# A change to a kernel

A Trainium2 kernel in raw Bass. Each change is traced through the code before it is run; then its result is given, and at the end why.

## The inputs

From the reference program:

~~~python
kernel_name = 'mk_gnn_ffn_d1_gnn_r8_2a9615'
~~~

The reference program's inputs, by name, type and shape:

~~~text
x: float32 [1250, 1024]
src: int32 [20000]
dst: int32 [20000]
edge_type_8: int32 [20000]
L0_gnn_weight: float32 [8, 1024, 1024]
L0_gnn_root: float32 [1024, 1024]
L0_gnn_bias: float32 [1024]
L0_gnn_w_gate: float32 [2048, 1024]
L0_gnn_b_gate: float32 [1024]
L0_ffn_weight: float32 [1024, 1024]
L0_ffn_gamma: float32 [1024]
L0_ffn_beta: float32 [1024]
~~~

## The kernel

This version passes the check below. Parts that the changes do not touch are left out, as marked.

~~~python
import contextlib
from contextlib import ExitStack
import concourse.bass as bass
from concourse import mybir
F32, F32R = mybir.dt.float32, mybir.dt.float32r
F16, BF16, I32 = mybir.dt.float16, mybir.dt.bfloat16, mybir.dt.int32
ALU = mybir.AluOpType
ACT = mybir.ActivationFunctionType
AX = mybir.AxisListType
P = 128
N, D, R, E = 1250, 1024, 8, 20000
TP = 125
NT = N // TP
KT = D // P
H = 512
NH = D // H
EC = E // TP
PAIRS = (E + NT * (2 * P - 1)) // (2 * P)
CH = 2 * PAIRS
AHEAD = 4
GS = 2 * AHEAD
CHX = CH + GS
STG = 4
NB = 5
LN_EPS = 1e-5
MAGIC = 1.5 * 2.0 ** 23
assert PAIRS % AHEAD == 0 and EC % NB == 0
def build(nc, x, src, dst, etype, wall, bias, bgate, wffn, gamma, beta, out):
    ctx = ExitStack()
    with ctx:
        def sb(name, shape, dt):
            return ctx.enter_context(nc.sbuf_tensor(name, shape, dt))
        def sem(name):
            return ctx.enter_context(nc.semaphore(name))
        y_dram = [nc.dram_tensor(f"y_dram{j}", [R * N, H], F32, kind="Internal").ap() for j in range(NH)]
        rz_dram = nc.dram_tensor("rz_dram", [2 * NH * N, H], F32, kind="Internal").ap()
        agg_dram = nc.dram_tensor("agg_dram", [N, H], F32, kind="Internal").ap()
        inv_dram = nc.dram_tensor("inv_dram", [P * NT * R, 1], F32, kind="Internal").ap()
        tern_dram = nc.dram_tensor("tern_dram", [KT * P, D], BF16, kind="Internal").ap()
        y2_dram = nc.dram_tensor("y2_dram", [N, D], F32, kind="Internal").ap()
        xn_dram = nc.dram_tensor("xn_dram", [N, D], F32, kind="Internal").ap()
        xt_hi = sb("xt_hi", [P, KT, N], F32R)
        xt_lo = sb("xt_lo", [P, KT, N], F32R)
        w_hi = sb("w_hi", [P, 2, KT, H], F32R)
        w_lo = sb("w_lo", [P, 2, KT, H], F32R)
        w_stage = sb("w_stage", [P, STG, H], F32)
        agg = sb("agg", [P, NT, H], F32)
# ... lines 48 to 65 left out
        def bank(name):
            return ctx.enter_context(nc.psum_tensor(name, [P, H], F32))
# ... lines 68 to 74 left out
        MB = len(mb)
        big = agg[:, :, :].rearrange("p t c -> p (t c)")
        gbig = gath[:, :, :].rearrange("p s c -> p (s c)")
        T = [big[:, i * D:(i + 1) * D] for i in range(5)]
        G = [gbig[:, i * D:(i + 1) * D] for i in range(3)]
        EV = evict[:, :, :].rearrange("p s c -> p (s c)")
        X0, X1 = extra[:, 0:D], extra[:, D:2 * D]
        gslot = [gath[:, i, :] for i in range(6)] + [extra[:, i * H:(i + 1) * H] for i in range(2)]
        U_left = [extra[:, i * H:(i + 1) * H] for i in (2, 3, 0, 1)]
        s_const = sem("s_const")
        s_x = [sem(f"s_x{t}") for t in range(NT)]
        s_dve = sem("s_dve")
        xl_ready = sem("xl_ready")
        tr_ready = sem("tr_ready")
        tr_hi = sem("tr_hi")
        tr_lo = sem("tr_lo")
# ... lines 91 to 93 left out
        oh_tile = sem("oh_tile")
        rank_ready = sem("rank_ready")
        rank_used = sem("rank_used")
        s_wf = [sem("s_wf0"), sem("s_wf1")]
        wf_used = sem("wf_used")
        tern_ready = sem("tern_ready")
        tern_t = sem("tern_t")
        tern_c = sem("tern_c")
        tern_st = [sem("tern_st0"), sem("tern_st1")]
        part_in = sem("part_in")
        part_out = sem("part_out")
        w_landed = [sem(f"w_landed{i}") for i in range(STG)]
        w_first = [sem(f"w_first{k}") for k in range(KT)]
        w_hi_done = sem("w_hi_done")
        w_lo_done = sem("w_lo_done")
        y_ready = sem("y_ready")
        y_free = sem("y_free")
        y_stored = [sem("y_stored0"), sem("y_stored1")]
        oh_ready = sem("oh_ready")
        oh_used = sem("oh_used")
        eq_ready = sem("eq_ready")
        idx_ready = sem("idx_ready")
        s_inv = sem("s_inv")
        scratch_free = sem("scratch_free")
        agg_set = sem("agg_set")
        agg_out = sem("agg_out")
        icopy = sem("icopy")
        icopy_seen = sem("icopy_seen")
        g_landed = [sem(f"g_landed{i}") for i in range(GS)]
        gw_landed = [sem(f"gw_landed{i}") for i in range(GS)]
        msg_hi_done = sem("msg_hi_done")
        msg_lo_done = sem("msg_lo_done")
        agg_mm = sem("agg_mm")
        agg_added = sem("agg_added")
        root_added = sem("root_added")
        ul_in = sem("ul_in")
# ... lines 130 to 134 left out
        a_in = [sem("a_in0"), sem("a_in1")]
        x_in = [sem("x_in0"), sem("x_in1")]
        z_in = [sem("z_in0"), sem("z_in1")]
        y2_out = [sem("y2_out0"), sem("y2_out1")]
        xn_out = [sem("xn_out0"), sem("xn_out1")]
        s_nm = sem("s_nm")
        th_done = sem("th_done")
        xl2_ready = sem("xl2_ready")
        base_step = sem('base_step')
        base_ready = sem("base_ready")
        s_bc = sem("s_bc")
        gate_ready = [sem("gate_ready0"), sem("gate_ready1")]
        gate_taken = sem("gate_taken")
        y2_ready = sem("y2_ready")
# ... lines 149 to 153 left out
        s_tern = sem("s_tern")
# ... lines 155 to 165 left out
        C16 = NT * EC
        cumT, cumI = big[:, 0:C16], big[:, C16:2 * C16]
        rankV = big[0:TP, 2 * C16:3 * C16]
        g16 = gbig[0:TP, :].bitcast(BF16)
        oh_t, low_tri, ones_b = g16[:, 0:C16], g16[:, C16:C16 + 128], g16[:, C16 + 128:C16 + 256]
        G2b = T[2]
        tern_out = [T[3].bitcast(BF16)[:, q * D:(q + 1) * D] for q in range(2)]
        big16 = big[0:TP, :].bitcast(F16)
        w_all = idx_all[:, 1, :].bitcast(F32)
        OHW = NB * (P + 2 * CH + CH + TP + 3 + NT * R)
        def batch_slot(s):
            at, res = s * OHW, []
            for w in (P, 2 * CH, CH, TP + 3, NT * R):
                res.append(big16[:, at:at + NB * w].rearrange("p (c w) -> p c w", c=NB))
                at += NB * w
            return res
        batches = [batch_slot(0), batch_slot(1)]
        tern_v = [gbig.bitcast(BF16)[:, i * D:(i + 1) * D] for i in range(6)] + \
                 [T[4].bitcast(BF16)[:, i * D:(i + 1) * D] for i in range(2)]
        tern_w = [q.bitcast(BF16).rearrange("p (o k c) -> p o k c", o=KT // 2, k=KT) for q in (big[:, D:3 * D], gbig[:, 0:2 * D])]
        WS = w_stage[:, :, :].rearrange("p s c -> p (s c)")
        A = [G[0], G[1]]
        Xx = [G[2], T[0]]
        Rr = [T[1], T[2]]
        Zz = [T[3], T[4]]
        Xn = [WS[:, 0:D], WS[:, D:2 * D]]
        Xe = [Xn[0], Xn[1], Xx[0]]
        Ze = [Zz[0], Zz[1], Xx[1]]
        E_ORDER = [NT - 2, NT - 1] + list(range(NT - 2))
        exb, evb = extra[:, :].bitcast(BF16), EV.bitcast(BF16)
        Qb = [exb[:, 0:D], exb[:, D:2 * D], exb[:, 2 * D:3 * D]]
        qT = [q[:, 0:KT * TP].rearrange("p (k n) -> p k n", k=KT) for q in (exb[:, 3 * D:4 * D], evb[:, 0:D])]
        XA = T + G + [X0, X1]
        TRANSPOSE_AT = {(0, 1): 1, (1, 5): 2, (2, 3): 3, (3, 3): 4, (4, 5): 5, (5, 1): 6, (5, 5): 7, (6, 1): 8, (6, 5): 9}
        LN_GROUPS = ((0, 2), (2, 5), (5, NT))
        first_stage = [w_stage[:, 2, :], w_stage[:, 3, :], evict[:, 0, :], evict[:, 1, :]] + [w_stage[:, k, :] for k in range(STG)]
        cntt, capt, base, delta_t, cap_i, tmp10 = (sm[:, 10 * i:10 * i + 10] for i in range(6))
        one_rstd = capt
        smc = lambda i: sm[:, 60 + i:61 + i]
        nmean = amax
# ... lines 206 to 211 left out
        outscale, gms = smc(2), smc(3)
        rows = lambda ap, t: ap[t * TP:(t + 1) * TP, :]
        rz_v = rz_dram.rearrange("(u n) c -> n u c", u=2 * NH)
        f = lambda ap: ap.bitcast(F32)
        pairs_b1 = [0] + [2 if m % 4 == 3 and m < 32 else 1 for m in range(1, 4 * NT - 3)] + [0] * 3
        pairs_c1 = [0] * 2 + [3, 2] * (NT - 1)
        pairs_c2 = [3, 2] * (NT - 2) + [3] + [0] * 3
        assert 2 * sum(pairs_b1) == PAIRS and sum(pairs_c1) + sum(pairs_c2) == PAIRS
        LOOPS = (
            (0, 1, 2, None, None),
# ... lines 222 to 225 left out
        ROOT_R = 17
        def stored(u):
            return (u - 1 if isinstance(u, int) and u > ROOT_R else u) * NT
        def loop(eng, iters):
            return eng.Fori(0, iters) if iters > 1 else contextlib.nullcontext(0)
        def sorts(n, s, m):
            return n == 2 and s * NT + m < EC // NB // 2
        block = ctx.enter_context(nc.Block())
        def with_pairs(n, s, m):
            pairs = LOOPS[n][3]
            if pairs is None:
                return []
            at = sum(pairs[:s * NT + m])
            return range(at, at + pairs[s * NT + m])
        def with_chunks(n, s, m):
            pairs = with_pairs(n, s, m)
            if not pairs:
                return []
            first, last = 2 * pairs[0], 2 * (pairs[-1] + 1)
            if LOOPS[n][4] == 1:
                if len(pairs) == 2:
                    first -= 1
                elif last < 2 * sum(LOOPS[n][3]):
                    last -= 1
            return range(first, last)
        def places(count):
            return PLACES.get(count, [KT - 1 - (count - 1 - q) * 6 // count for q in range(count)])
        PLACES = {5: (2, 3, 5, 6, 7)}
        def before(n):
            return sum(lp[1] * sum(lp[3]) for lp in LOOPS[:n] if lp[3] and lp[4] == LOOPS[n][4])
        def lo_half(dve, n0, t):
            for h in range(2):
                dve.wait_ge(tr_hi, n0 + h + 1)
                dst3 = (xt_lo[:, 4 * h:4 * h + 4, t * TP:(t + 1) * TP])
                hi3 = f(xt_hi[:, 4 * h:4 * h + 4, t * TP:(t + 1) * TP])
                dve.tensor_tensor(dst3, tb[h][:, 0:4 * TP].rearrange("p (k n) -> p k n", k=4), hi3,
                                  ALU.subtract).then_inc(tr_lo, 1)
        @block.sync
        def _(sp):
            def load_w(g, k):
                sp.dma_start(w_stage[:, k % STG, :], wall[g * P:(g + 1) * P, :]).then_inc(w_landed[k % STG], 16)
            def load_x(t):
                sp.dma_start(XA[t][0:TP, :], rows(x, t)).then_inc(s_x[t], 16)
            def load_first(k):
                if k >= 6:
                    sp.wait_ge(w_lo_done, k - 5)
                sp.dma_start(first_stage[k], wall[k * P:(k + 1) * P, :]).then_inc(w_first[k], 16)
            for t in range(2):
# ... lines 274 to 283 left out
            for n, (first, iters, units, _, half) in enumerate(LOOPS):
                table, t0 = ((y_dram[0], 0), (y_dram[1], 8), (rz_dram, 16))[0 if first < 8 else 1 if first < 16 else 2]
                with loop(sp, iters) as i:
                    for s in range(units):
                        u = i * units + (first + s)
                        for m in range(NT):
                            if m < KT:
                                sp.wait_ge(w_lo_done, u * KT + (KT + m - STG + 1))
                                sp.dma_start(w_stage[:, m % STG, :], wall[bass.ds(u * (KT * P) + (KT + m) * P, P), :]
                                             ).then_inc(w_landed[m % STG], 16)
                            if n == 0 and s == 0 and m == 7:
                                sp.wait_ge(tr_lo, 2 * NT)
                                for a, t in ((src, ei[0]), (dst, ei[1]), (etype, ex[11].bitcast(I32))):
# ... lines 297 to 301 left out
                            if (n, s, m) == (5, 0, 4):
                                sp.wait_ge(u_summed, 16)
                                for t in range(2):
                                    sp.dma_start(U_left[t][0:TP, :], rz_dram[t * TP:(t + 1) * TP, :]).then_inc(ul_in, 16)
                            if (n, s) == (5, 1) and m >= 6:
                                sp.wait_ge(w_lo_done, 21 * KT + m - 6 - STG + 1)
                                load_w(21 * KT + m - 6, m - 6)
                            if (n, s, m) == (5, 1, 8):
                                sp.wait_ge(agg_added, 2 * PAIRS + MB)
                                for t in (2, 3):
                                    sp.dma_start(U_left[t][0:TP, :], rz_dram[t * TP:(t + 1) * TP, :]).then_inc(ul2_in, 16)
                                sp.dma_start(rz_dram[N:2 * N, :].rearrange("(t p) c -> p t c", p=TP), agg[0:TP, :, :]
                                             ).then_inc(ur_out, 16)
                            if n == 1 and s == 1 and m < KT:
                                sp.wait_ge(tern_c, m + 1)
                                sp.dma_start(tern_dram[m * P:(m + 1) * P, :], tern_out[m % 2]
                                             ).then_inc(tern_st[m % 2], 16)
            for k in range(STG, KT):
                sp.wait_ge(w_lo_done, 21 * KT + k - STG + 1)
                load_w(21 * KT + k, k)
            def load_u(t):
                sp.dma_start(A[t % 2][0:TP, :].rearrange("p (u c) -> p u c", u=2), rz_v[t * TP:(t + 1) * TP, 0:2, :]
                             ).then_inc(a_in[t % 2], 16)
            sp.wait_ge(ur_out, 16)
            for t in range(NT + 2):
                s = t % 2
                if t < NT:
                    if t >= 2:
                        sp.wait_ge(base_ready, t - 1)
                        load_u(t)
                        sp.wait_ge(y2_ready, 2 * (t - 1))
                    elif t == 1:
                        sp.wait_ge(th_done, 2)
                        sp.wait_ge(tr_ready, 2 * NT + 4)
                    sp.dma_start(Xx[s][0:TP, :], rows(x, t)).then_inc(x_in[s], 16)
                if 2 <= t < NT:
                    sp.wait_ge(y2_ready, 2 * (t - 1))
                    sp.dma_start(rows(y2_dram, t - 2), Zz[s][0:TP, :]).then_inc(y2_out[s], 16)
                    sp.wait_ge(y2_out[s], 16 * (t // 2))
                    sp.wait_ge(n_ready, t - 1)
                if t < NT:
                    sp.dma_start(Zz[s][0:TP, :].rearrange("p (u c) -> p u c", u=2), rz_v[t * TP:(t + 1) * TP, 2:4, :]
                                 ).then_inc(z_in[s], 16)
                if 2 <= t < NT:
                    sp.wait_ge(xn_ready, t - 1)
                    sp.dma_start(rows(xn_dram, t - 2), Xn[s][0:TP, :]).then_inc(xn_out[s], 16)
            def load_y(v):
                if v >= 3:
                    sp.wait_ge(o_out[v % 3], 16 * (v // 3))
                sp.dma_start(Ze[v % 3][0:TP, :], rows(y2_dram, E_ORDER[v])).then_inc(ze_in[v % 3], 16)
            ternary = tern_dram.rearrange("(o p) c -> p o c", p=P)
            sp.wait_ge(base_ready, NT)
            sp.wait_ge(xl2_ready, NT)
            sp.dma_start(tern_w[1].rearrange("p o k c -> p o (k c)"), ternary[:, 4:8, :]).then_inc(s_tern, 16)
            sp.wait_ge(y2_ready, 2 * NT)
            for q in range(2):
                sp.wait_ge(y2_out[q], 16 * (NT // 2 - 1))
                sp.wait_ge(xn_out[q], 16 * (NT // 2 - 1))
            sp.dma_start(Xe[2][0:TP, :], rows(xn_dram, E_ORDER[2])).then_inc(xe_in[2], 16)
            sp.dma_start(tern_w[0].rearrange("p o k c -> p o (k c)"), ternary[:, 0:4, :]).then_inc(s_tern, 16)
            load_y(2)
            for v in range(NT):
                sp.wait_ge(f_done, 2 * (v + 1))
                sp.dma_start(rows(out, E_ORDER[v]), Ze[v % 3][0:TP, :]).then_inc(o_out[v % 3], 16)
                if v + 3 < NT:
                    load_y(v + 3)
# ... lines 368 to 370 left out
        def _(pe):
            def transpose_tile(src_tile, n0):
                for h in range(2):
                    if n0 + h >= 2:
                        pe.wait_ge(tr_lo, n0 + h - 1)
                    for q in range(4):
                        ins = pe.transpose(tb[h][:, q * TP:(q + 1) * TP],
                                           src_tile[0:TP, (4 * h + q) * P:(4 * h + q + 1) * P], ident[0:TP, 0:TP])
                    ins.then_inc(tr_ready, 1)
            def transpose_u(t):
                for h, part in enumerate((U_left[t][0:TP, :], agg[0:TP, t, :])):
                    pe.wait_ge(tr_lo, 2 * NT + 2 * t + h - 1)
                    for q in range(4):
                        ins = pe.transpose(tb[h][:, q * TP:(q + 1) * TP], part[:, q * P:(q + 1) * P], ident[0:TP, 0:TP])
                    ins.then_inc(tr_ready, 1)
            def ranks():
                w2 = 2 * EC
                pe.wait_ge(s_const, 7)
                pe.wait_ge(oh_tile, 1)
                for q in range(NT // 2):
                    for n, tri, m in ((2 * q, ones_b, P), (2 * q + 1, low_tri, TP)):
                        if n >= 2:
                            pe.wait_ge(rank_used, n - 1)
                        pe.matmul(ab[n % 2][0:m, 0:w2], tri[:, 0:m], oh_t[:, q * w2:(q + 1) * w2], start=True, stop=True
                                  ).then_inc(rank_ready, 1)
            def chunk(c, e, pair, b):
                pe.wait_ge(msg_lo_done, c + 1)
                if e == 0:
                    pe.wait_ge(agg_added, pair + 1)
                pe.matmul(mb[b][0:TP, :], onehot[:, e, 0:TP], msg_hi[:, e, :], start=e == 0, stop=False)
                pe.matmul(mb[b][0:TP, :], onehot[:, e, 0:TP], msg_lo[:, e, :], start=False, stop=e == 1
                          ).then_inc(agg_mm, 1)
            def sort_batch(b, s):
                ohl, rhs, _, ohlow, oh80 = batches[s]
                pe.wait_ge(oh_ready, b + 1)
                for c in range(NB):
                    end = c == NB - 1
                    pe.matmul(perm_b[:, 0:2 * CH], ohl[:, c, :], rhs[:, c, :], start=False, stop=end, skip_group_check=True)
                    ins = pe.matmul(cnt_b[0:TP, 0:NT * R], ohlow[:, c, 0:TP], oh80[:, c, :], start=False, stop=end,
                                    skip_group_check=True)
                ins.then_inc(oh_used, 1)
            def products(bank_j, s, k, m):
                xh, xl = xt_hi[:, k, m * TP:(m + 1) * TP], xt_lo[:, k, m * TP:(m + 1) * TP]
                o = bank_j[0:TP, :]
                pe.matmul(o, xh, w_hi[:, s, k, :], start=k == 0, stop=False)
                pe.matmul(o, xh, w_lo[:, s, k, :], start=False, stop=False)
                return pe.matmul(o, xl, w_hi[:, s, k, :], start=False, stop=k == KT - 1)
            pe.wait_ge(s_const, 5)
            for n, (first, iters, units, pairs, half) in enumerate(LOOPS):
                with loop(pe, iters) as i:
                    for s in range(units):
                        for m in range(NT):
# ... lines 423 to 440 left out
                            for k in range(KT):
                                if m == 0:
                                    pe.wait_ge(w_lo_done, u * KT + (k + 1))
                                ins = products(yb[m % 2], s % 2, k, m)
                                if k == KT - 1:
                                    ins.then_inc(y_ready, 1)
                                for c in gaps.get(k, []):
                                    chunk(*c)
                                if n == 0 and s == 0 and (m, k) in TRANSPOSE_AT:
                                    t = TRANSPOSE_AT[m, k]
                                    pe.wait_ge(xl_ready, t + 1)
                                    transpose_tile(XA[t], 2 * t)
                            if n == 0 and (s, m) == (1, 3):
                                ranks()
                            if n == 1 and s == 1 and m < KT:
                                pe.wait_ge(tern_ready, m + 1)
                                if m >= 2:
# ... lines 458 to 461 left out
                                ins.then_inc(tern_t, 1)
                            if n == 1 and (s, m) == (1, NT - 1):
                                z = idx_all[:, :, :].rearrange("p a c -> p (a c)").bitcast(F16)
                                pe.matmul(perm_b[:, 0:2 * CH], z[:, 0:P], z[:, 0:2 * CH], start=True, stop=True)
                                pe.matmul(cnt_b[0:TP, 0:NT * R], z[:, 0:TP], z[:, 0:NT * R], start=True, stop=True)
                            if sorts(n, s, m):
                                sort_batch(i * (EC // NB // 2) + (s * NT + m), m % 2)
                            if (n, s) == (5, 1) and m in (7, 8):
                                pe.wait_ge(ul_in, 32)
                                pe.wait_ge(agg_added, 2 * PAIRS + MB)
                                transpose_u(m - 7)
            def gate(t, j):
                pe.wait_ge(tr_lo, 2 * NT + 2 * (t + 1))
                if t >= 2:
                    pe.wait_ge(gate_taken, 2 * (t - 2) + j + 1)
                for k in range(KT):
                    if t == 0:
                        pe.wait_ge(w_lo_done, (20 + j) * KT + k + 1)
                    ins = products(gb[t % 2][j], j, k, t)
                ins.then_inc(gate_ready[j], 1)
            def transpose_a(t):
                pe.wait_ge(a_in[t % 2], 16 * (t // 2))
                transpose_tile(A[t % 2], 2 * NT + 2 * t)
            pe.wait_ge(y_free, stored(20) + 2)
            pe.wait_ge(ul2_in, 32)
            for t in (2, 3):
                transpose_u(t)
            for t, j in ((0, 0), (1, 0), (0, 1), (1, 1)):
                gate(t, j)
            for t in range(2, NT):
                gate(t, 0)
                if 2 < t < NT - 1:
                    transpose_a(t + 1)
                gate(t, 1)
            def transpose_q(t):
                pe.wait_ge(q_ready, t + 1)
                if t >= 2:
                    pe.wait_ge(qt_done, t - 1)
                else:
                    pe.wait_ge(tr_lo, 4 * NT)
                tbb = tb[t % 2][:, :].bitcast(BF16)
                for k in range(KT):
                    ins = pe.transpose(tbb[:, k * P:k * P + TP], Qb[t % 3][0:TP, k * P:(k + 1) * P], ident_b[0:TP, 0:TP])
                ins.then_inc(qt_ready, 1)
# ... lines 506 to 521 left out
        def _(act):
            def tr_half(n, t, h):
                act.wait_ge(tr_ready, n + 1)
                act.activation(xt_hi[:, 4 * h:4 * h + 4, t * TP:(t + 1) * TP],
                               tb[h][:, 0:4 * TP].rearrange("p (k n) -> p k n", k=4), ACT.Copy).then_inc(tr_hi, 1)
            def w_split_hi(landed, s, k):
                act.wait_ge(w_landed[k % STG], landed)
                act.activation(w_hi[:, s, k, :], w_stage[:, k % STG, :], ACT.Copy).then_inc(w_hi_done, 1)
            def first_hi(k):
                act.wait_ge(w_first[k], 16)
                act.activation(w_hi[:, 0, k, :], first_stage[k], ACT.Copy).then_inc(w_hi_done, 1)
            def sqrt_group(g):
                t0, t1 = LN_GROUPS[g]
                act.wait_ge(sd_ready, g + 1)
                act.activation(mv[0:TP, t0:t1, 1], mv[0:TP, t0:t1, 1], ACT.Sqrt).then_inc(sd_done, 1)
# ... lines 537 to 546 left out
            for n, (first, iters, units, pairs, half) in enumerate(LOOPS):
                with loop(act, iters) as i:
                    for s in range(units):
                        u = i * units + (first + s)
                        for m in range(NT):
# ... lines 552 to 559 left out
                            def next_weights():
                                if 1 <= m <= KT:
                                    k = m - 1
                                    if k == 0 and first + s > 0:
                                        act.wait_ge(y_ready, u * NT)
                                    w_split_hi(u * 32 + 16 * (k // STG + 1), (s + 1) % 2, k)
# ... lines 566 to 582 left out
                            if (n, s) != (4, 1):
                                act.wait_ge(y_ready, u * NT + (m + 1))
                                if n == 0 and s == 0 and m == 0:
                                    act.wait_ge(w_lo_done, 4)
                                if n > 0 or s > 0 or m > 1:
                                    act.wait_ge(y_stored[m % 2], stored(u) * 8 + 16 * (m // 2))
                                act.activation(evict[0:TP, m % 2, :], yb[m % 2][0:TP, :], ACT.Copy).then_inc(y_free, 1)
                            if (n, s) == (5, 1) and m in (7, 8):
                                for h in range(2):
                                    tr_half(2 * NT + 2 * (m - 7) + h, m - 7, h)
                            if n == 1 and s == 1 and m < KT:
                                act.wait_ge(tern_t, m + 1)
                                if m >= 2:
                                    act.wait_ge(tern_st[m % 2], 16 * (m // 2))
                                act.activation(tern_out[m % 2], tb[m % 2][:, :].bitcast(BF16), ACT.Copy
                                               ).then_inc(tern_c, 1)
            def tanh(t):
                s = t % 2
                if t >= 2:
                    act.wait_ge(y2_ready, 2 * (t - 1))
                    act.wait_ge(a_in[s], 16 * (t // 2))
                    act.activation(Rr[s][0:TP, :], A[s][0:TP, :], ACT.Tanh).then_inc(th_done, 1)
                else:
                    act.wait_ge(ur_out, 16)
                    act.wait_ge(tr_ready, 2 * NT + 8)
                    for h, part in enumerate((U_left[t][0:TP, :], agg[0:TP, t, :])):
                        ins = act.activation(Rr[s][0:TP, h * H:(h + 1) * H], part, ACT.Tanh)
                    ins.then_inc(th_done, 1)
                act.wait_ge(th_done, t + 1)
                act.wait_ge(x_in[s], 16 * (t // 2 + 1))
                act.wait_ge(s_nm, 1)
                act.activation(A[s][0:TP, :], Xx[s][0:TP, :], ACT.Identity, bias=nmean[0:TP, t:t + 1],
                               scale=mv[0:TP, t, 1:2])
                act.activation(Xx[s][0:TP, :], Xx[s][0:TP, :], ACT.Identity, bias=nmean[0:TP, t:t + 1],
                               scale=one_rstd[0:TP, t:t + 1]).then_inc(xl2_ready, 1)
            act.wait_ge(y_ready, 20 * NT)
            for t in (2, 3):
                for h in range(2):
                    tr_half(2 * NT + 2 * t + h, t, h)
                for k in range(2 * (t - 2), 2 * (t - 1)):
                    w_split_hi(16 * (20 * 2 + k // STG + 1), 1, k)
            for k in range(4, KT):
                w_split_hi(16 * (20 * 2 + k // STG + 1), 1, k)
            for t in range(2):
                tanh(t)
            for t in range(NT):
                act.wait_ge(sd_ready, len(LN_GROUPS) + t + 1)
                act.activation(sm[0:TP, 0:1], sm[0:TP, 0:1], ACT.Sqrt).then_inc(sd_done, 1)
                if t + 2 < NT:
                    if t >= 2:
                        for h in range(2):
                            tr_half(2 * NT + 2 * (t + 2) + h, t + 2, h)
                    tanh(t + 2)
            for t in range(NT):
                act.wait_ge(qt_ready, t + 1)
                if t >= 2:
                    act.wait_ge(f_ready, 2 * (t - 1))
                act.activation(qT[t % 2], tb[t % 2][:, :].bitcast(BF16).rearrange("p (k n) -> p k n", k=KT)[:, :, 0:TP],
                               ACT.Copy).then_inc(qt_done, 1)
                if t + 3 < NT:
                    act.wait_ge(q_ready, t + 1)
                    act.dma_start(Xe[t % 3][0:TP, :], rows(xn_dram, E_ORDER[t + 3])).then_inc(xe_in[t % 3], 16)
        @block.vector
        def _(dve):
            steps = [0]
            def done(ins):
                steps[0] += 1
                ins.then_inc(s_dve, 1)
                dve.wait_ge(s_dve, steps[0])
            dve.sem_inc(agg_added, MB)
            def row_stats(tile, mean_var, wait=True):
                for h in range(2):
                    done(dve.bn_stats(stats[0:TP, h, :], tile[:, h * H:(h + 1) * H]))
                done(dve.bn_aggr(mean_var, stats[0:TP, 0:2, :].rearrange("p a b -> p (a b)")))
            def normalise(t):
                dve.tensor_scalar(XA[t][0:TP, :], XA[t][0:TP, :], mv[0:TP, t, 0:1], mv[0:TP, t, 1:2], ALU.subtract, ALU.mult
                                  ).then_inc(xl_ready, 1)
            def statistics(t):
                dve.wait_ge(s_x[t], 16)
                row_stats(XA[t][0:TP, :], mv[0:TP, t, :])
            def roots(g):
                t0, t1 = LN_GROUPS[g]
                dve.tensor_scalar(mv[0:TP, t0:t1, 1], mv[0:TP, t0:t1, 1], LN_EPS, None, ALU.add).then_inc(sd_ready, 1)
                dve.wait_ge(sd_done, g + 1)
                done(dve.reciprocal(mv[0:TP, t0:t1, 1], mv[0:TP, t0:t1, 1]))
                for t in range(t0, t1):
                    normalise(t)
            def split_x(t):
                lo_half(dve, 2 * t, t)
# ... lines 672 to 703 left out
            for q in range(NT // 2):
                for n, dest, m in ((2 * q, cumT, P), (2 * q + 1, rankV, TP)):
                    dve.wait_ge(rank_ready, n + 1)
                    dve.tensor_copy(dest[:, q * w2:(q + 1) * w2], ab[n % 2][0:m, 0:w2]).then_inc(rank_used, 1)
            dve.wait_ge(rank_used, NT)
            done(dve.tensor_tensor(rankV, rankV, cumT[0:TP, :], ALU.subtract))
# ... lines 710 to 750 left out
            for o in range(KT):
                dve.wait_ge(s_wf[o % 2], 16 * (KT // 2 + o // 2 + 1))
                w = T[o % 2]
                done(dve.tensor_scalar(G2b, w, nthr, None, ALU.is_lt))
                dve.scalar_tensor_tensor(tern_v[o], w, thr, G2b, ALU.is_gt, ALU.subtract).then_inc(tern_ready, 1)
                dve.wait_ge(tern_ready, o + 1)
                done(dve.scalar_tensor_tensor(G2b, w, 1.0, tern_v[o], ALU.mult, ALU.mult, accum_out=asum[:, o:o + 1]))
# ... lines 758 to 764 left out
            dve.sem_inc(oh_used, 2)
            def bc(ap, w):
                return ap.unsqueeze(2).to_broadcast([TP, NB, w])
            def io(w):
                return iota[0:TP, 0:w].unsqueeze(1).to_broadcast([TP, NB, w])
# ... lines 770 to 802 left out
            def split(c, at, half):
                e, s6, n = at % 2, at % GS, c + half * CH
                factor = w_slot[:, s6, :] if half == 0 else w_all[:, bass.ds(c, 1)]
                dve.wait_ge(agg_mm, n + 1)
                dve.tensor_scalar(onehot[:, e, 0:TP], iota[:, 0:TP], low_s[:, bass.ds(c, 1)], None, ALU.is_equal)
                dve.wait_ge(msg_hi_done, n + 1)
                dve.scalar_tensor_tensor(msg_lo[:, e, :], gslot[s6], factor, f(msg_hi[:, e, :]),
                                         ALU.mult, ALU.subtract).then_inc(msg_lo_done, 1)
                if half == 0:
                    dve.tensor_copy(w_all[:, bass.ds(c, 1)], w_slot[:, s6, :]).then_inc(w_kept, 1)
            def add(p, at, half):
                v = dve.value_load(tile_i[0:1, bass.ds(p, 1)], min_val=0, max_val=NT - 1)
                dve.wait_ge(agg_mm, 2 * p + (2 * half * PAIRS + 4))
                dve.wait_ge(agg_added, p + (half * PAIRS + MB))
                acc = agg[0:TP, bass.ds(v, 1), :]
                dve.tensor_tensor(acc, acc, mb[at % MB][0:TP, :].unsqueeze(1), ALU.add).then_inc(agg_added, 1)
            def edges(first, last, half):
                def step(p, at):
                    for e in range(2):
                        split(2 * p + (2 + e), 2 * at + 2 + e, half)
                    add(p, at, half)
# ... lines 824 to 829 left out
                for p in range(first, last):
                    if p + 1 < PAIRS:
                        step(p, p)
                    else:
                        add(p, p, half)
            dve.wait_ge(idx_ready, 2)
            for half in range(NH):
# ... lines 837 to 839 left out
                if half == 0:
                    edges(0, PAIRS, 0)
                    continue
                at = sum(pairs_c1[:NT])
                edges(0, at, 1)
                for m in range(NT):
                    edges(at, at + pairs_c1[NT + m], 1)
                    at += pairs_c1[NT + m]
                    dve.wait_ge(y_ready, ROOT_R * NT + m + 1)
                    dve.wait_ge(agg_added, PAIRS + at + MB)
                    dve.tensor_tensor(agg[0:TP, m, :], yb[m % 2][0:TP, :], agg[0:TP, m, :], ALU.add).then_inc(root_added, 1)
                    dve.wait_ge(root_added, m + 1)
                edges(at, PAIRS, 1)
            done(dve.tensor_tensor(nmean[0:TP, :], mv[0:TP, :, 0], mv[0:TP, :, 1], ALU.mult))
            done(dve.tensor_scalar(one_rstd[0:TP, :], mv[0:TP, :, 1], 1.0, None, ALU.add))
            dve.tensor_scalar(nmean[0:TP, :], nmean[0:TP, :], -1.0, None, ALU.mult).then_inc(s_nm, 1)
            for t in range(4):
                lo_half(dve, 2 * NT + 2 * t, t)
            mvt = sm[0:TP, 2:4]
            for t in range(NT):
                s = t % 2
                r, z, xn = (b[s][0:TP, :] for b in (Rr, Zz, Xn))
                dve.wait_ge(base_ready, t + 1)
                for j in range(NH):
                    zj, rj = (b[:, j * H:(j + 1) * H] for b in (z, r))
                    dve.wait_ge(gate_ready[j], t + 1)
                    dve.tensor_tensor(rj, gb[t % 2][j][0:TP, :], rj, ALU.mult).then_inc(gate_taken, 1)
                    dve.wait_ge(gate_taken, 2 * t + j + 1)
                    dve.tensor_tensor(zj, zj, rj, ALU.add).then_inc(y2_ready, 1)
                    dve.wait_ge(y2_ready, 2 * t + j + 1)
                    done(dve.bn_stats(stats[0:TP, j, :], zj))
                done(dve.bn_aggr(mvt, stats[0:TP, 0:2, :].rearrange("p a b -> p (a b)")))
                done(dve.tensor_scalar(sm[0:TP, 1:2], mvt[:, 1:2], LN_EPS, LN_EPS, ALU.add, ALU.mult))
                dve.tensor_tensor(sm[0:TP, 0:1], sm[0:TP, 1:2], mvt[:, 1:2], ALU.add).then_inc(sd_ready, 1)
                if t >= 2:
                    dve.wait_ge(xn_out[s], 16 * (t // 2))
                else:
                    dve.wait_ge(s_bc, 32)
                dve.scalar_tensor_tensor(xn, z, mvt[:, 0:1], X0[0:TP, :], ALU.subtract, ALU.mult).then_inc(n_ready, 1)
                dve.wait_ge(sd_done, len(LN_GROUPS) + t + 1)
                done(dve.reciprocal(sm[0:TP, 0:1], sm[0:TP, 0:1]))
                dve.wait_ge(n_ready, t + 1)
                dve.scalar_tensor_tensor(xn, xn, sm[0:TP, 0:1], X1[0:TP, :], ALU.mult, ALU.add).then_inc(xn_ready, 1)
                dve.wait_ge(xn_ready, t + 1)
                dve.tensor_reduce(amax[0:TP, t:t + 1], xn, AX.X, ALU.max, apply_absolute_value=True).then_inc(xn_maxed, 1)
# ... lines 885 to 917 left out
        def _(pool):
# ... lines 919 to 928 left out
            pool.sem_inc(agg_mm, 2)
            def w_split_lo(done_hi, s, k):
                pool.wait_ge(w_hi_done, done_hi)
                pool.tensor_tensor(w_lo[:, s, k, :], w_stage[:, k % STG, :], f(w_hi[:, s, k, :]), ALU.subtract
                                   ).then_inc(w_lo_done, 1)
            for k in range(KT):
                pool.wait_ge(w_hi_done, k + 1)
                pool.tensor_tensor(w_lo[:, 0, k, :], first_stage[k], f(w_hi[:, 0, k, :]), ALU.subtract).then_inc(w_lo_done, 1)
            def triangles():
                pool.wait_ge(tr_lo, 2 * NT)
                pool.memset(ones_b, 1.0)
                pool.memset(low_tri, 1.0).then_inc(s_const, 1)
                pool.wait_ge(s_const, 6)
                pool.affine_select(out=low_tri, in_=low_tri, compare_op=ALU.is_gt, fill=0.0, base=0,
                                   pattern=[[1, 128]], channel_multiplier=-1).then_inc(s_const, 1)
            def load_ffn(o):
                if o >= 2:
                    pool.wait_ge(wf_used, o - 1)
                if o >= KT:
                    pool.wait_ge(scratch_free, 1)
                pool.dma_start(T[o % 2], wffn[(o % KT) * P:(o % KT + 1) * P, :]).then_inc(s_wf[o % 2], 16)
            def part_sum(n):
                pool.wait_ge(part_in, n + 1)
                pool.partition_all_reduce(psums[:, 0:2], both, P, bass.bass_isa.ReduceOp.add).then_inc(part_out, 1)
# ... lines 953 to 965 left out
            def set_agg(half):
                pool.dma_start(agg[0:TP, :, :], bias[half * H:(half + 1) * H].unsqueeze(0).unsqueeze(0).to_broadcast([TP, NT, H])
                               ).then_inc(agg_set, 16)
            for n, (first, iters, units, pairs, half) in enumerate(LOOPS):
                if n == 3:
                    pool.wait_ge(idx_ready, 1)
                    pool.dma_start(inv_dram.rearrange("(p c) o -> p (c o)", p=P), big[:, 2048:2048 + NT * R]).then_inc(s_inv, 16)
                    pool.wait_ge(s_inv, 16)
                    pool.wait_ge(idx_ready, 2)
                    set_agg(0)
                if n == 4:
                    pool.wait_ge(agg_added, PAIRS + MB)
                    pool.dma_start(agg_dram.rearrange("(t p) c -> p t c", p=TP), agg[0:TP, :, :]).then_inc(agg_out, 16)
                    pool.wait_ge(agg_out, 16)
# ... lines 980 to 989 left out
                with loop(pool, iters) as i:
                    for s in range(units):
                        u = i * units + (first + s)
                        for m in range(NT):
                            for p in with_pairs(n, s, m):
                                q = before(n) + p
                                if half == 1 and q + AHEAD >= PAIRS:
                                    continue
                                pool.wait_ge(msg_lo_done, i * (2 * sum(pairs)) + (2 * (q + 1) + half * CH))
# ... lines 999 to 1001 left out
                            if 1 <= m <= KT:
                                w_split_lo(u * KT + (KT + m), (s + 1) % 2, m - 1)
                            if (n, s, m) == (4, 1, 2):
                                for q in range(2):
                                    pool.wait_ge(y_stored[q], 16 * ROOT_R * NT // 2)
                                pool.dma_start(rz_dram[0:N, :], agg_dram, accum_op=ALU.add, max_dma_last_dim=4 * H
                                               ).then_inc(u_summed, 16)
                            if n == 0 and s == 0 and m == 7:
                                triangles()
                            if n == 0 and s == 0 and 6 <= m:
                                load_ffn(2 * m - 12)
                                load_ffn(2 * m - 11)
                            if n == 0 and (s, m) == (1, 2):
                                part_sum(0)
                            if n == 1 and s == 0 and m < KT:
                                load_ffn(KT + m)
                            if n == 1 and (s, m) == (1, NT - 1):
                                part_sum(1)
            for k in range(KT):
                w_split_lo(21 * KT + k + 1, 1, k)
            for q in range(2):
                pool.wait_ge(y_stored[q], 8 * stored(20))
            pool.dma_start(EV[0:TP, :], bgate.unsqueeze(0).to_broadcast([TP, D])).then_inc(s_bg, 16)
            pool.wait_ge(agg_added, 2 * PAIRS + MB)
            pool.wait_ge(th_done, 2)
            pool.wait_ge(tr_ready, 2 * NT + 8)
            for ap, dest in ((gamma, X0), (beta, X1)):
                pool.dma_start(dest[0:TP, :], ap.unsqueeze(0).to_broadcast([TP, D])).then_inc(s_bc, 16)
            for t in range(NT):
                s = t % 2
                a, xx, r, z = (b[s][0:TP, :] for b in (A, Xx, Rr, Zz))
                pool.wait_ge(xl2_ready, t + 1)
                pool.tensor_tensor(r, r, a, ALU.subtract)
                if t == 0:
                    pool.wait_ge(s_bg, 16)
                pool.wait_ge(z_in[s], 16 * (t // 2 + 1))
                pool.tensor_tensor(z, z, EV[0:TP, :], ALU.add).then_inc(base_step, 1)
                pool.wait_ge(base_step, 2 * t + 1)
                pool.tensor_tensor(z, z, r, ALU.mult).then_inc(base_step, 1)
                pool.wait_ge(base_step, 2 * t + 2)
                pool.tensor_tensor(z, z, xx, ALU.add).then_inc(base_ready, 1)
            pool.wait_ge(gm_in, 1)
            pool.partition_all_reduce(gms[0:TP, :], gmx[0:TP, :], TP, bass.bass_isa.ReduceOp.max).then_inc(gm_out, 1)
def kernel(**inputs):
    import numpy as np
    from concourse import bacc
    from concourse.bass_utils import run_bass_kernel_spmd
    a = {k: np.asarray(v) for k, v in inputs.items()}
    rel, root, wg = a["L0_gnn_weight"], a["L0_gnn_root"], a["L0_gnn_w_gate"]
    mats = [(rel[r], j) for j in range(NH) for r in range(R)]
    mats += [(m, j) for m in (root, wg[D:], wg[:D]) for j in range(NH)]
    wall = np.concatenate([m[:, j * H:(j + 1) * H] for m, j in mats], axis=0)
    arrays = {
        "x": a["x"], "src": a["src"], "dst": a["dst"], "edge_type": a["edge_type_8"], "weights": wall,
        "bias": a["L0_gnn_bias"], "b_gate": a["L0_gnn_b_gate"], "ffn_weight": a["L0_ffn_weight"],
        "ffn_gamma": a["L0_ffn_gamma"], "ffn_beta": a["L0_ffn_beta"],
    }
    arrays = {k: np.ascontiguousarray(v) for k, v in arrays.items()}
    nc = bacc.Bacc("TRN2", target_bir_lowering=False, num_devices=1)
    args = [nc.dram_tensor(f"in_{k}", v.shape, mybir.dt.from_np(v.dtype), kind="ExternalInput").ap()
            for k, v in arrays.items()]
    args.append(nc.dram_tensor("out_y", (N, D), F32, kind="ExternalOutput").ap())
    build(nc, *args)
    r = run_bass_kernel_spmd(nc, [{f"in_{k}": v for k, v in arrays.items()}], core_ids=[0])
    return r.results[0]["out_y"]
~~~

## The check

Each version is built for the chip and then run in the instruction-level simulator with its race detector on. The run must end, and the outputs must be finite and agree with the reference within bounds. A version can fail by a data race, a semaphore race, a deadlock, NaN or inf, wrong values, a read of memory that it has not written, or a refusal by the build. The simulator fills memory that was never written with NaN and refuses most reads of bytes that still belong to an earlier tile.

## Change 1, to the kernel above

~~~diff
--- before.py
+++ after.py
@@ -106,6 +106,7 @@
         w_first = [sem(f"w_first{k}") for k in range(KT)]
         w_hi_done = sem("w_hi_done")
         w_lo_done = sem("w_lo_done")
+        last_lo = sem("last_lo")
         y_ready = sem("y_ready")
         y_free = sem("y_free")
         y_stored = [sem("y_stored0"), sem("y_stored1")]
@@ -186,8 +187,8 @@
         WS = w_stage[:, :, :].rearrange("p s c -> p (s c)")
         A = [G[0], G[1]]
         Xx = [G[2], T[0]]
-        Rr = [T[1], T[2]]
-        Zz = [T[3], T[4]]
+        Rr = [T[3], T[4]]
+        Zz = [T[1], T[2]]
         Xn = [WS[:, 0:D], WS[:, D:2 * D]]
         Xe = [Xn[0], Xn[1], Xx[0]]
         Ze = [Zz[0], Zz[1], Xx[1]]
@@ -316,32 +317,37 @@
                                 sp.wait_ge(tern_c, m + 1)
                                 sp.dma_start(tern_dram[m * P:(m + 1) * P, :], tern_out[m % 2]
                                              ).then_inc(tern_st[m % 2], 16)
-            for k in range(STG, KT):
-                sp.wait_ge(w_lo_done, 21 * KT + k - STG + 1)
-                load_w(21 * KT + k, k)
             def load_u(t):
                 sp.dma_start(A[t % 2][0:TP, :].rearrange("p (u c) -> p u c", u=2), rz_v[t * TP:(t + 1) * TP, 0:2, :]
                              ).then_inc(a_in[t % 2], 16)
+            def load_xd(t):
+                sp.dma_start(Xx[t % 2][0:TP, :], rows(x, t)).then_inc(x_in[t % 2], 16)
+            def load_z(t):
+                sp.dma_start(Zz[t % 2][0:TP, :].rearrange("p (u c) -> p u c", u=2), rz_v[t * TP:(t + 1) * TP, 2:4, :]
+                             ).then_inc(z_in[t % 2], 16)
+            load_xd(0)
             sp.wait_ge(ur_out, 16)
-            for t in range(NT + 2):
+            sp.wait_ge(tr_ready, 2 * NT + 8)
+            load_z(0)
+            sp.wait_ge(th_done, 2)
+            load_xd(1)
+            load_z(1)
+            for k in range(STG, KT):
+                sp.wait_ge(last_lo, k - STG + 1)
+                load_w(21 * KT + k, k)
+            for t in range(2, NT + 2):
                 s = t % 2
                 if t < NT:
-                    if t >= 2:
-                        sp.wait_ge(base_ready, t - 1)
-                        load_u(t)
-                        sp.wait_ge(y2_ready, 2 * (t - 1))
-                    elif t == 1:
-                        sp.wait_ge(th_done, 2)
-                        sp.wait_ge(tr_ready, 2 * NT + 4)
-                    sp.dma_start(Xx[s][0:TP, :], rows(x, t)).then_inc(x_in[s], 16)
+                    sp.wait_ge(base_ready, t - 1)
+                    load_u(t)
+                    load_xd(t)
                 if 2 <= t < NT:
                     sp.wait_ge(y2_ready, 2 * (t - 1))
                     sp.dma_start(rows(y2_dram, t - 2), Zz[s][0:TP, :]).then_inc(y2_out[s], 16)
                     sp.wait_ge(y2_out[s], 16 * (t // 2))
                     sp.wait_ge(n_ready, t - 1)
                 if t < NT:
-                    sp.dma_start(Zz[s][0:TP, :].rearrange("p (u c) -> p u c", u=2), rz_v[t * TP:(t + 1) * TP, 2:4, :]
-                                 ).then_inc(z_in[s], 16)
+                    load_z(t)
                 if 2 <= t < NT:
                     sp.wait_ge(xn_ready, t - 1)
                     sp.dma_start(rows(xn_dram, t - 2), Xn[s][0:TP, :]).then_inc(xn_out[s], 16)
@@ -475,8 +481,10 @@
                 if t >= 2:
                     pe.wait_ge(gate_taken, 2 * (t - 2) + j + 1)
                 for k in range(KT):
-                    if t == 0:
-                        pe.wait_ge(w_lo_done, (20 + j) * KT + k + 1)
+                    if t == 0 and j == 0:
+                        pe.wait_ge(w_lo_done, 20 * KT + k + 1)
+                    elif t == 0:
+                        pe.wait_ge(last_lo, k + 1)
                     ins = products(gb[t % 2][j], j, k, t)
                 ins.then_inc(gate_ready[j], 1)
             def transpose_a(t):
@@ -596,7 +604,7 @@
                                     act.wait_ge(tern_st[m % 2], 16 * (m // 2))
                                 act.activation(tern_out[m % 2], tb[m % 2][:, :].bitcast(BF16), ACT.Copy
                                                ).then_inc(tern_c, 1)
-            def tanh(t):
+            def tanh_u(t):
                 s = t % 2
                 if t >= 2:
                     act.wait_ge(y2_ready, 2 * (t - 1))
@@ -604,10 +612,11 @@
                     act.activation(Rr[s][0:TP, :], A[s][0:TP, :], ACT.Tanh).then_inc(th_done, 1)
                 else:
                     act.wait_ge(ur_out, 16)
-                    act.wait_ge(tr_ready, 2 * NT + 8)
                     for h, part in enumerate((U_left[t][0:TP, :], agg[0:TP, t, :])):
                         ins = act.activation(Rr[s][0:TP, h * H:(h + 1) * H], part, ACT.Tanh)
                     ins.then_inc(th_done, 1)
+            def norm_x(t):
+                s = t % 2
                 act.wait_ge(th_done, t + 1)
                 act.wait_ge(x_in[s], 16 * (t // 2 + 1))
                 act.wait_ge(s_nm, 1)
@@ -619,12 +628,12 @@
             for t in (2, 3):
                 for h in range(2):
                     tr_half(2 * NT + 2 * t + h, t, h)
-                for k in range(2 * (t - 2), 2 * (t - 1)):
-                    w_split_hi(16 * (20 * 2 + k // STG + 1), 1, k)
-            for k in range(4, KT):
+            tanh_u(0)
+            tanh_u(1)
+            norm_x(0)
+            for k in range(KT):
                 w_split_hi(16 * (20 * 2 + k // STG + 1), 1, k)
-            for t in range(2):
-                tanh(t)
+            norm_x(1)
             for t in range(NT):
                 act.wait_ge(sd_ready, len(LN_GROUPS) + t + 1)
                 act.activation(sm[0:TP, 0:1], sm[0:TP, 0:1], ACT.Sqrt).then_inc(sd_done, 1)
@@ -632,7 +641,8 @@
                     if t >= 2:
                         for h in range(2):
                             tr_half(2 * NT + 2 * (t + 2) + h, t + 2, h)
-                    tanh(t + 2)
+                    tanh_u(t + 2)
+                    norm_x(t + 2)
             for t in range(NT):
                 act.wait_ge(qt_ready, t + 1)
                 if t >= 2:
@@ -855,6 +865,9 @@
             dve.tensor_scalar(nmean[0:TP, :], nmean[0:TP, :], -1.0, None, ALU.mult).then_inc(s_nm, 1)
             for t in range(4):
                 lo_half(dve, 2 * NT + 2 * t, t)
+            for k in range(KT):
+                dve.wait_ge(w_hi_done, 21 * KT + k + 1)
+                dve.tensor_tensor(w_lo[:, 1, k, :], w_stage[:, k % STG, :], f(w_hi[:, 1, k, :]), ALU.subtract).then_inc(last_lo, 1)
             mvt = sm[0:TP, 2:4]
             for t in range(NT):
                 s = t % 2
@@ -1017,16 +1030,9 @@
                                 load_ffn(KT + m)
                             if n == 1 and (s, m) == (1, NT - 1):
                                 part_sum(1)
-            for k in range(KT):
-                w_split_lo(21 * KT + k + 1, 1, k)
             for q in range(2):
                 pool.wait_ge(y_stored[q], 8 * stored(20))
             pool.dma_start(EV[0:TP, :], bgate.unsqueeze(0).to_broadcast([TP, D])).then_inc(s_bg, 16)
-            pool.wait_ge(agg_added, 2 * PAIRS + MB)
-            pool.wait_ge(th_done, 2)
-            pool.wait_ge(tr_ready, 2 * NT + 8)
-            for ap, dest in ((gamma, X0), (beta, X1)):
-                pool.dma_start(dest[0:TP, :], ap.unsqueeze(0).to_broadcast([TP, D])).then_inc(s_bc, 16)
             for t in range(NT):
                 s = t % 2
                 a, xx, r, z = (b[s][0:TP, :] for b in (A, Xx, Rr, Zz))
@@ -1040,6 +1046,12 @@
                 pool.tensor_tensor(z, z, r, ALU.mult).then_inc(base_step, 1)
                 pool.wait_ge(base_step, 2 * t + 2)
                 pool.tensor_tensor(z, z, xx, ALU.add).then_inc(base_ready, 1)
+                if t == 0:
+                    pool.wait_ge(agg_added, 2 * PAIRS + MB)
+                    pool.wait_ge(th_done, 2)
+                    pool.wait_ge(tr_ready, 2 * NT + 8)
+                    for ap, dest in ((gamma, X0), (beta, X1)):
+                        pool.dma_start(dest[0:TP, :], ap.unsqueeze(0).to_broadcast([TP, D])).then_inc(s_bc, 16)
             pool.wait_ge(gm_in, 1)
             pool.partition_all_reduce(gms[0:TP, :], gmx[0:TP, :], TP, bass.bass_isa.ReduceOp.max).then_inc(gm_out, 1)
 def kernel(**inputs):
~~~

### Trace

1. The diff, in order.
- A new semaphore `last_lo`.
- `Rr` moves from T[1], T[2] to T[3], T[4]. `Zz` moves from T[3], T[4] to T[1], T[2]. `Ze` is built from `Zz`, so it moves too.
- SP: the k = 4..7 loads of unit 21 move after the loads for tiles 0 and 1 and now wait on `last_lo`. `load_xd` and `load_z` are split out. The `y2_ready` wait before the Xx load for t >= 2 goes.
- PE `gate(0, 1)` waits on `last_lo`.
- ACT: `tanh` becomes `tanh_u` and `norm_x`. The `tr_ready, 2 * NT + 8` wait goes, and the unit 21 hi splits move between `norm_x(0)` and `norm_x(1)`.
- DVE gains eight w_lo subtractions that increment `last_lo`.
- Pool loses those subtractions, and its gamma/beta loads move behind tile 0.

2. Geometry. `agg` is [P, 10, 512], so `big` has 5120 columns. T[0] is agg tiles 0-1 (columns 0..1023), T[1] tiles 2-3, T[2] tiles 4-5, T[3] tiles 6-7 and T[4] tiles 8-9.

3. May `tanh_u(0)` write Rr[0] = T[3] without the `tr_ready` wait? `transpose_u` reads agg tiles 0..3 only, which are T[0] and T[1]. The store of all of agg also reads T[3], and `act.wait_ge(ur_out, 16)` covers it. That store was itself issued after `sp.wait_ge(agg_added, 2 * PAIRS + MB)`. Rr[1] = T[4] has the same cover.

4. Early loads. `load_xd(0)` writes Xx[0] = G[2], gath slots 4 and 5, before the `ur_out` wait. SP already waited for the last `agg_added` at (5, 1, 8), and each add waits for the matmuls of its messages, so the gather slots are dead. `load_z(0)` writes T[1], which `transpose_u(2)` and `transpose_u(3)` read. `sp.wait_ge(tr_ready, 2 * NT + 8)` stands before it. `load_xd(1)` writes T[0], read by `tanh_u` and `transpose_u(0)`, `(1)`; `th_done >= 2` and the same `tr_ready` wait cover both. `load_z(1)` writes T[2], which only the agg store read.

5. For t >= 2, `load_xd(t)` waits only for `base_ready >= t - 1`. Pool's last read of Xx of tile t-2 is `pool.tensor_tensor(z, z, xx, ALU.add).then_inc(base_ready, 1)`, and ACT's in-place write precedes it through `xl2_ready`. The removed `y2_ready` wait protected nothing in Xx. At t = 2 the second x_in[0] increment follows base_ready 1, which already needed x_in[0] >= 16, so the waits stay unambiguous.

6. The last weights. At k = 0 DVE waits for w_hi_done 169 (21*8+1), after ACT waited for `y_ready, 20 * NT`; PE is therefore finished with w_lo[:, 1]. Slots: k = 4 reuses slot 0 and SP waits for `last_lo >= 1`; k = 7 reuses slot 3 and waits for `last_lo >= 4`. k = 0..3 keep their loads in unit 19. An F32 minus F32 into F32R is the form `lo_half` already uses on this engine, and both SBUF inputs start at partition 0.

7. Is there a cycle? ACT at k = 4 needs SP's load, which needs last_lo 1 and, earlier in SP's order, th_done 2. Both tanh_u calls precede the splits. DVE reaches the splits after `lo_half` for t = 0..3, which need tr_hi from ACT, issued before tanh_u. PE's `transpose_u(3)` needs tr_lo 2NT+6 at most, from `lo_half` of tiles 0..2. `norm_x(1)` needs x_in[1], issued before the k loads. No instruction waits on a later one.

8. Pool. The load of EV waits for both `y_stored` at 8*190 = 1520, which is 95 stores each, so evict is free. Gamma and beta go to X0 and X1, the old U_left; `th_done`, `tr_ready` and `agg_added` are still waited for first. DVE waits for `s_bc, 32` at tile 0 after base_ready 1, and Pool needs nothing from DVE's tile loop in between. That closes.

9. Xn lies over w_stage. DVE's own splits now read w_stage before DVE writes xn of tile 0. PE's `gate(0, 1)` waits for last_lo 8, and DVE waits for gate_ready[1] before writing xn, so those reads are complete.

10. Who else uses T[1] and T[2] under another name? `tern_w = [... for q in (big[:, D:3 * D], gbig[:, 0:2 * D])]` is untouched. tern_w[0] is columns 1024..3071, exactly T[1] and T[2]. Its load moves 4*8*128 = 4096 bf16, or 2048 fp32 columns per partition, so it fills both. They used to be Rr, dead by then; they are now Zz[0] and Zz[1].

11. What is live in Zz when tern_w[0] is loaded? `E_ORDER` starts with tiles 8 and 9. `rows(y2_dram, t - 2)` stores run for t = 2..9, hence tiles 0..7 only, and SP calls `load_y(2)` and later. So the y2 of tiles 8 and 9 stays only in Ze[0] = Zz[0] = T[1] and Ze[1] = Zz[1] = T[2], until `sp.dma_start(rows(out, E_ORDER[v]), Ze[v % 3]...)`.

12. What orders the load against DVE? Before it SP waits for base_ready 10, xl2_ready 10, `y2_ready, 2 * NT` = 20, y2_out >= 64 and xn_out >= 64. The last two are met by tiles 0..7. y2_ready 20 is raised by tile 9's second half, `dve.tensor_tensor(zj, zj, rj, ALU.add)`. After that increment DVE still executes `dve.bn_stats(stats[0:TP, j, :], zj)` and then `dve.scalar_tensor_tensor(xn, z, mvt[:, 0:1], X0...)`, both reading z = T[2]. The increment that marks the second read is n_ready 10. SP's n_ready waits stop at t - 1 = 8.

13. Could another wait close that gap? SP's next instructions after `y2_ready` 20 are the y2_out and xn_out waits, the load into Xe[2] and the load into tern_w[0]. None waits for n_ready 10 or xn_ready 10. So an SP-queue DMA writes T[2] while DVE may still read it; nothing orders the pair. The same load destroys the y2 of tiles 8 and 9, so output rows 1000..1249 would be wrong even with favourable timing. The final DVE and PE lines are partly left out, but the conflict in step 12 uses printed lines only.

14. Weighing. The waits and the new split close. The swap of `Rr` and `Zz` leaves tern_w[0] on top of the retained y2 tiles. First met is the unordered DMA write of T[2] against DVE's reads of tile 9, present on every schedule because no semaphore links them. The wrong values follow later, at the output. A data race is the expected first report.

Verdict before the run: it fails with a data race (chance of passing: 3 in 100).

### Result

The version failed with a data race.

~~~text
RaceCondition: Single-core race (core 0)
WRITE(agg) without proper synchronization with prior op READ(agg) which is DVE instruction #1611, but this WRITE is only synchronized with DVE instructions through #1610. The current op is SDMA packets on HWDGE queue of SP (qSPDynamicHW) engines 0,1,2,3,4,5,6,7,8,9,10,11,12,13,14,15 (#438 on engine 0).
Prior Instruction I-13518 : DVE BNStats wait:S[y2_ready]>=20 out=[dt.float32@stats_set+6:[[12, 125], [1, 6]]] in=[dt.float32@agg_set+2560:[[5120, 125], [1, 512]]]  update:S[s_dve]++1
Current Instruction I-1627 :  SP DMACopy out=[dt.bfloat16@agg_set+2048:[[10240, 128], [1024, 4], [1, 1024]]] in=[dt.bfloat16@tern_dram_set:[[1024, 128], [131072, 4], [1, 1024]]] queue=qSPDynamicHW mode=Copy oob_is_err=True cce_op=AluOpType.bypass single_packet=False ant_dge_precooked=True  update:S[s_tern]+=16
~~~

## Trying a fix

Steps 10 to 13 found this fault. The message's write at agg+2048, in bf16, starts at fp32 column 1024, the first column of tern_w[0]; its BNStats read at agg+2560 is the second half of Zz[1] = T[2], with y2_ready at 20. The repair tried here moves tern_w[0] onto the dead Rr pair, since a wait would leave the retained y2 overwritten.

~~~diff
--- before.py
+++ after.py
@@ -184,5 +184,5 @@
         tern_v = [gbig.bitcast(BF16)[:, i * D:(i + 1) * D] for i in range(6)] + \
                  [T[4].bitcast(BF16)[:, i * D:(i + 1) * D] for i in range(2)]
-        tern_w = [q.bitcast(BF16).rearrange("p (o k c) -> p o k c", o=KT // 2, k=KT) for q in (big[:, D:3 * D], gbig[:, 0:2 * D])]
+        tern_w = [q.bitcast(BF16).rearrange("p (o k c) -> p o k c", o=KT // 2, k=KT) for q in (big[:, 3 * D:5 * D], gbig[:, 0:2 * D])]
         WS = w_stage[:, :, :].rearrange("p s c -> p (s c)")
         A = [G[0], G[1]]
~~~

Columns 3072..5119 are T[3] and T[4], and big ends at 5120, so the load fits. The last reads of Rr are Pool's, covered by base_ready 10, and DVE's addition into zj, covered by y2_ready 20. Tiles 8 and 9 keep their y2 in T[1] and T[2]. The risks are a left-out line that names T[3] or T[4] directly, and a second fault in the reordered startup; the printed waits there close. Chance of passing: 91 in 100.

The patched version passed the check.

The pass confirms that the load can lie on T[3] and T[4]; the patched version was not run on a chip. The patch cures the fault. It adds no wait and gives up no part of the change. Swapping `Rr` and `Zz` back would also clear the alias, but would lose the early `tanh_u` writes into T[3] and T[4]. The startup reordering passed together with the patch, and no hunk of it was run alone.

## Why change 1 failed

The rule comes from the code and the message: a wait on a compute instruction's increment covers that engine's compute up to it, and not reads that the same engine issues afterwards. Before the change, T[1] and T[2] held `Rr`, whose last DVE read raises that count.

A chip would be harmed too. The Trainium skill's overview calls unsynchronised concurrent access to the same memory a real hazard.

The trace in hindsight. Steps 10 to 13 decided it, and they hold. Step 12 named both late readers, and the run reported the first. Step 4 is false in "T[2], which only the agg store read": DVE's `add` and the root addition also read agg tiles 4 and 5. That is harmless to the finding. The overwritten y2 of tiles 8 and 9 (output rows 1000..1249) is absent from the patched version; its wrong values were not seen in a run, because the race was reported first. The pass also supports the closings of steps 3 to 9 in the simulator. The final DVE and PE lines are left out, but the finding did not need them.

To carry over. When a change swaps which slices of a shared buffer two names use, look for every other view cut from that buffer by raw columns, here `tern_w`. Check that the wait before each later write to such a view covers the last read of its new occupant, and that the occupant is dead by then.
